# A change to a kernel

A Trainium2 kernel in Tile for eight cores. Each change is traced through the code before it is run; then its result is given, and at the end why.

## The reference

~~~python
import numpy as np
import jax
import jax.numpy as jnp
def _softmax(x, axis=-1):
    return jax.nn.softmax(x, axis=axis)
def _gelu(x):
    return jax.nn.gelu(x, approximate=True)
def _silu(x):
    return jax.nn.silu(x)
def _sigmoid(x):
    return jax.nn.sigmoid(x)
def _layernorm(x, axis=-1, eps=1e-05):
    m = jnp.mean(x, axis=axis, keepdims=True)
    v = jnp.var(x, axis=axis, keepdims=True)
    return (x - m) / jnp.sqrt(v + eps)
def _scatter_add(tgt, idx, src, axis=0):
    return tgt.at[idx].add(src)
def _segment_sum(src, seg, n):
    return jax.ops.segment_sum(src, seg, n)
kernel_name = 'mk_seq_postln_d1_jaxref_r4_ab91af'
def setup_float32(seed: int=0):
    np.random.seed(seed)
    _w = jnp.asarray
    def _L0_attn_setup():
        import jax, jax.numpy as jnp
        import numpy as np
        H, HKV, HD = (16, 4, 128)
        def _rope(x, cos, sin):
            xr = x.reshape(*x.shape[:-1], HD // 2, 2)
            a, b = (xr[..., 0], xr[..., 1])
            c = cos[None, :, None, :]
            s = sin[None, :, None, :]
            return jnp.stack([a * c - b * s, a * s + b * c], axis=-1).reshape(x.shape)
        key = jax.random.key(0)
        ks = jax.random.split(key, 5)
        B, T, C = (2, 512, 512)
        std = 0.02
        return {'x': jax.random.normal(ks[0], (B, T, C), jnp.float32), 'Wq': jax.random.normal(ks[1], (C, H * HD), jnp.float32) * std, 'bq': jnp.zeros((H * HD,), jnp.float32), 'Wk': jax.random.normal(ks[2], (C, HKV * HD), jnp.float32) * std, 'bk': jnp.zeros((HKV * HD,), jnp.float32), 'Wv': jax.random.normal(ks[3], (C, HKV * HD), jnp.float32) * std, 'bv': jnp.zeros((HKV * HD,), jnp.float32), 'Wo': jax.random.normal(ks[4], (H * HD, C), jnp.float32) * std, 'bo': jnp.zeros((C,), jnp.float32)}
    _L0_attn_in = _L0_attn_setup()
    def _L0_ffn_setup():
        import jax, jax.numpy as jnp
        import numpy as np
        TOP_K = 8
        CAPACITY = 256
        key = jax.random.key(0)
        k1, k2, k3, k4 = jax.random.split(key, 4)
        B, S, H, E, I = (2, 256, 512, 64, 192)
        hidden_states = jax.random.normal(k1, (B, S, H), dtype=jnp.float32)
        router_weight = jax.random.normal(k2, (E, H), dtype=jnp.float32) * 0.02
        gate_up_proj = jax.random.normal(k3, (E, H, 2 * I), dtype=jnp.float32) * 0.02
        down_proj = jax.random.normal(k4, (E, I, H), dtype=jnp.float32) * 0.02
        return {'hidden_states': hidden_states, 'router_weight': router_weight, 'gate_up_proj': gate_up_proj, 'down_proj': down_proj}
    _L0_ffn_in = _L0_ffn_setup()
    _d = {'L0_attn_x': _L0_attn_in['x'], 'L0_attn_Wq': _L0_attn_in['Wq'], 'L0_attn_bq': _L0_attn_in['bq'], 'L0_attn_Wk': _L0_attn_in['Wk'], 'L0_attn_bk': _L0_attn_in['bk'], 'L0_attn_Wv': _L0_attn_in['Wv'], 'L0_attn_bv': _L0_attn_in['bv'], 'L0_attn_Wo': _L0_attn_in['Wo'], 'L0_attn_bo': _L0_attn_in['bo'], 'L0_ffn_router_weight': _L0_ffn_in['router_weight'], 'L0_ffn_gate_up_proj': _L0_ffn_in['gate_up_proj'], 'L0_ffn_down_proj': _L0_ffn_in['down_proj']}
    _x0 = _d['L0_attn_x']
    _d['L0_attn_x'] = jax.random.normal(jax.random.fold_in(jax.random.key(0), 1), (1, 2048, 512), dtype=_x0.dtype)
    del _x0
    return _d
def reference_float32(L0_attn_x, L0_attn_Wq, L0_attn_bq, L0_attn_Wk, L0_attn_bk, L0_attn_Wv, L0_attn_bv, L0_attn_Wo, L0_attn_bo, L0_ffn_router_weight, L0_ffn_gate_up_proj, L0_ffn_down_proj):
    def _L0_attn_ref(x, Wq, bq, Wk, bk, Wv, bv, Wo, bo):
        import jax, jax.numpy as jnp
        import numpy as np
        H, HKV, HD = (16, 4, 128)
        def _rope(x, cos, sin):
            xr = x.reshape(*x.shape[:-1], HD // 2, 2)
            a, b = (xr[..., 0], xr[..., 1])
            c = cos[None, :, None, :]
            s = sin[None, :, None, :]
            return jnp.stack([a * c - b * s, a * s + b * c], axis=-1).reshape(x.shape)
        B, T, C = x.shape
        G = H // HKV
        q = (x @ Wq + bq).reshape(B, T, H, HD)
        k = (x @ Wk + bk).reshape(B, T, HKV, HD)
        v = (x @ Wv + bv).reshape(B, T, HKV, HD)
        theta = 1.0 / 10000.0 ** (jnp.arange(0, HD, 2, dtype=jnp.float32) / HD)
        freqs = jnp.arange(T, dtype=jnp.float32)[:, None] * theta[None, :]
        cos, sin = (jnp.cos(freqs), jnp.sin(freqs))
        q = _rope(q, cos, sin)
        k = _rope(k, cos, sin)
        q = q.transpose(0, 2, 1, 3).reshape(B, G, HKV, T, HD)
        k = k.transpose(0, 2, 1, 3)
        v = v.transpose(0, 2, 1, 3)
        scale = 1.0 / np.sqrt(H).astype(np.float32)
        scores = jnp.einsum('bgjtd,bjsd->bgjts', q, k) * scale
        mask = jnp.tril(jnp.ones((T, T), dtype=bool))
        scores = jnp.where(mask[None, None, None], scores, -jnp.inf)
        wei = jax.nn.softmax(scores, axis=-1)
        out = jnp.einsum('bgjts,bjsd->bgjtd', wei, v)
        out = out.transpose(0, 3, 1, 2, 4).reshape(B, T, H * HD)
        return out @ Wo + bo
    def _L0_ffn_ref(hidden_states, router_weight, gate_up_proj, down_proj):
        import jax, jax.numpy as jnp
        import numpy as np
        TOP_K = 8
        CAPACITY = 256
        B, S, H = hidden_states.shape
        E = router_weight.shape[0]
        K, C = (TOP_K, CAPACITY)
        x = hidden_states.reshape(-1, H)
        logits = x @ router_weight.T
        probs = jax.nn.softmax(logits, axis=-1)
        topw, topi = jax.lax.top_k(probs, K)
        topw = topw / jnp.sum(topw, axis=-1, keepdims=True)
        flat_e = topi.reshape(-1)
        oh = jax.nn.one_hot(flat_e, E, dtype=jnp.int32)
        pos = jnp.take_along_axis(jnp.cumsum(oh, axis=0), flat_e[:, None], axis=1)[:, 0] - 1
        x_rep = jnp.repeat(x, K, axis=0)
        xe = jnp.zeros((E, C, H), x.dtype).at[flat_e, pos].set(x_rep, mode='drop')
        gu = jnp.einsum('ech,ehf->ecf', xe, gate_up_proj)
        g, u = jnp.split(gu, 2, axis=-1)
        h = jax.nn.silu(g) * u
        ye = jnp.einsum('eci,eih->ech', h, down_proj)
        valid = pos < C
        y_flat = jnp.where(valid[:, None], ye[flat_e, jnp.minimum(pos, C - 1)], 0.0)
        y = jnp.sum(y_flat.reshape(-1, K, H) * topw.reshape(-1, K)[..., None], axis=1)
        return y.reshape(B, S, H)
    x = L0_attn_x
    x = _layernorm(x + _L0_attn_ref(x, L0_attn_Wq, L0_attn_bq, L0_attn_Wk, L0_attn_bk, L0_attn_Wv, L0_attn_bv, L0_attn_Wo, L0_attn_bo), axis=-1)
    x = _layernorm(x + _L0_ffn_ref(x, L0_ffn_router_weight, L0_ffn_gate_up_proj, L0_ffn_down_proj), axis=-1)
    return x
_drawn_inputs = setup_float32
def setup_float32(seed=0):
    import zlib
    import numpy as np
    out = dict(_drawn_inputs(seed))
    spreads = {'L0_attn_bq': (0.0, 0.8),
     'L0_attn_bk': (0.0, 0.8),
     'L0_attn_bv': (0.0, 0.1),
     'L0_attn_bo': (0.0, 0.1)}
    factors = {'L0_attn_Wq': 3.572,
     'L0_attn_Wk': 3.514,
     'L0_ffn_router_weight': 5.471,
     'L0_ffn_gate_up_proj': 4.936,
     'L0_ffn_down_proj': 4.934}
    for name, (base, spread) in spreads.items():
        noise = np.random.default_rng([zlib.crc32(name.encode()), seed]).standard_normal(out[name].shape)
        drawn = base * np.exp(spread * noise) if base else spread * noise
        out[name] = jnp.asarray(drawn.astype(out[name].dtype))
    for name, factor in factors.items():
        out[name] = (out[name] * factor).astype(out[name].dtype)
    return out
def setup_inputs():
    return {k: jnp.asarray(v).astype(jnp.bfloat16) for k, v in setup_float32(0).items()}
def reference(**inputs):
    out = reference_float32(**{k: v.astype(jnp.float32) for k, v in inputs.items()})
    return jax.tree.map(lambda v: v.astype(jnp.bfloat16), out)
~~~

## The kernel

This version passes the check below. Parts that the changes do not touch are left out, as marked.

~~~python
import contextlib
import ml_dtypes
import numpy as np
import concourse.bass as bass
from concourse import mybir
BF = mybir.dt.bfloat16
F32 = mybir.dt.float32
I32 = mybir.dt.int32
U32 = mybir.dt.uint32
FR = mybir.dt.float32r
KM = 64.0
LMIN, LMAX = 1e-30, 1e30
A = mybir.ActivationFunctionType
O = mybir.AluOpType
X = mybir.AxisListType.X
G8 = [list(range(8))]
T, C, NB = 2048, 512, 16
def input_shard_spec():
    return {
        "L0_attn_Wk": (None, ("core_a", "core_b")),
        "L0_attn_bk": (("core_a", "core_b"),),
        "L0_attn_Wv": (None, ("core_a", "core_b")),
        "L0_attn_bv": (("core_a", "core_b"),),
        "L0_attn_Wq": (None, "hbm"),
        "L0_attn_bq": ("hbm",),
        "L0_ffn_gate_up_proj": (("core_a", "core_b", "hbm"), None, None),
        "L0_ffn_down_proj": (("core_a", "core_b", "hbm"), None, None),
    }
CONST = {}
def _consts():
    bf = ml_dtypes.bfloat16
    p = np.arange(128)
    cols = {}
    cols["ident"] = np.eye(128)
    cols["ustrict"] = (p[:, None] < p[None, :]).astype(float)
    cols["ones"] = np.ones((128, 128))
    cols["iota1"] = np.tile(np.repeat(np.arange(16.0), 8)[None], (128, 1))
    cols["iota2"] = np.tile(np.repeat(np.arange(16.0) + 1, 8)[None], (128, 1))
    cols["diag"] = (p[:, None] % 8 == np.arange(8)[None]).astype(float)
    cols["diagx"] = np.tile(cols["diag"], (1, 48))
    cols["diag16"] = (p[:, None] // 16 == np.arange(8)[None]).astype(float)
    cols["delta"] = (p[:, None] // 8 == np.arange(16)[None]).astype(float)
    cols["bidx"] = np.tile(np.repeat(np.arange(16.0) + 1, 8)[None], (128, 1))
# ... lines 44 to 62 left out
def kernel(tc, ins, outs):
# ... lines 64 to 70 left out
    x1_d = nc.dram_tensor("x1_d", [T, C], BF)
    y_d = [nc.dram_tensor(f"y{k}_d", [T + 128, C], BF) for k in range(2)]
    env = (off, packed, c_packed, c_pf, c_tab, c_idf, pid, x1_d, y_d)
    unsafe = _run(tc, ins, outs, env, False)
    with tc.If(unsafe > 0):
        _run(tc, ins, outs, env, True)
def _run(tc, ins, outs, env, safe):
    nc = tc.nc
# ... lines 79 to 81 left out
    with tc.sbuf_pool(name="cst", bufs=1) as cst, tc.sbuf_pool(name="wk", bufs=2) as wk:
        def T1(shape, dt, name, tag=None):
            return cst.tile(shape, dt, name=name, tag=tag or name)
        cp = T1([128, packed.shape[1]], BF, "cp")
        nc.scalar.dma_start(out=cp[:, 0:128], in_=c_packed[:, 0:128])
        x_sb = T1([128, NB, C], BF, "x_sb", tag="big0")
        xv = x_d.rearrange("(b p) c -> p b c", p=128)
        tab_sb = T1([128, 4, 2, 512], F32, "tab_sb", tag="big1")
        def cc(k):
            return cp[:, off[k][0]:off[k][0] + off[k][1]]
        ident = cc("ident")
        j = pid // 2
        wq = T1([128, 4, 2, 128], BF, "wq")
# ... lines 95 to 105 left out
        def load_x(i):
            nc.sync.dma_start(out=x_sb[:, 4 * i:4 * i + 4, :], in_=xv[:, 4 * i:4 * i + 4, :])
        def load_tab(i):
            nc.sync.dma_start(out=tab_sb[:, i], in_=c_tab[128 * i:128 * i + 128, :].rearrange("p (s t) -> p s t", s=2))
        warm = T1([128, 1], F32, "warm")
        nc.vector.memset(warm[:], 0.0)
        nc.scalar.activation(warm[:], warm[:], A.Exp)
        for h in range(2):
            nc.sync.dma_start(out=x_sb[:, 2 * h:2 * h + 2, :], in_=xv[:, 2 * h:2 * h + 2, :])
# ... lines 115 to 122 left out
        nc.sync.dma_start(out=wv_sb[:], in_=ins["L0_attn_Wv"].rearrange("(p a) n -> p a n", a=4))
        nc.sync.dma_start(out=cp[:, 128:], in_=c_packed[:, 128:])
        bqkf = T1([128, 3], F32, "bqkf")
        nc.gpsimd.tensor_scalar(bqkf[:, 2:3], bqk[:, 2:3], KM, None, op0=O.mult)
# ... lines 127 to 139 left out
        def late_loads():
            wov = ins["L0_attn_Wo"].rearrange("(h p) n -> p h n", p=128)
            for h in range(0, 16, 4):
                nc.vector.tensor_copy(wo[:, h:h + 4, 0:1], xT[:, 0:4, 512:513])
                nc.gpsimd.dma_start(out=wo[:, h:h + 4, :], in_=wov[:, h:h + 4, :])
        def zero_y():
            nc.vector.tensor_scalar(zt[:], xT[:, 0, 512:1024], 0.0, None, op0=O.mult)
            for k in range(2):
                nc.sync.dma_start(out=y_d[k][:, :].rearrange("(a p) c -> p a c", p=128), in_=zt[:].unsqueeze(1).to_broadcast([128, 17, C]))
# ... lines 149 to 154 left out
        nc.vector.memset(ones32[:], 1.0)
        onesr = T1([128, 128], FR, "onesr")
        nc.vector.tensor_copy(onesr[:], ones32[:])
        idr = T1([128, 128], FR, "idr")
        nc.vector.tensor_copy(idr[:], idf[:])
# ... lines 160 to 162 left out
        D = T1([128, 2, 3, 16], F32, "D")
# ... lines 164 to 178 left out
        SWAP = [i ^ 1 for i in range(32)]
        with tc.psum_pool(name="psS", bufs=2) as psS, tc.psum_pool(name="psV", bufs=2) as psV, tc.psum_pool(name="psM", bufs=1) as psM:
            cnt = [0]
            def alt():
                cnt[0] += 1
                return "mi" if cnt[0] % 2 else "mj"
            def transpose_x(g):
                ps = psM.tile([128, 4, 256], BF, name="ps", tag=alt())
                for bb in range(2):
                    for a in range(4):
                        nc.tensor.transpose(ps[:, a, bb * 128:bb * 128 + 128], x_sb[:, 2 * g + bb, :].rearrange("p (q a) -> p a q", a=4)[:, a, :], ident)
                if g == 1:
                    nc.vector.tensor_copy(xT[:, :, g * 256:g * 256 + 256], ps[:])
                else:
                    nc.scalar.copy(xT[:, :, g * 256:g * 256 + 256], ps[:])
            def proj(n, s):
                ps = psM.tile([128, 512], F32, name="ps", tag=alt())
                for a in range(4):
                    w = wq[:, a, s, :] if s < 2 else wk_sb[:, a, :]
                    nc.tensor.matmul(ps[:], lhsT=w, rhs=xT[:, a, n * 512:n * 512 + 512], start=(a == 0), stop=(a == 3))
                raw = at.tile([128, 512], F32, name="raw")
                nc.scalar.activation(raw[:], ps[:], A.Identity, bias=bqkf[:, s:s + 1], scale=1.0 if s < 2 else KM)
                sw = at.tile([128, 512], F32, name="sw")
                nc.vector.stream_shuffle(sw[:].bitcast(U32), raw[:].bitcast(U32), SWAP)
                rope_eng = nc.vector if n == 0 else nc.gpsimd
                rope_eng.tensor_tensor(out=raw[:], in0=raw[:], in1=tab_sb[:, n, 0], op=O.mult)
                nc.vector.tensor_tensor(out=sw[:], in0=sw[:], in1=tab_sb[:, n, 1], op=O.mult)
                rope_eng.tensor_tensor(out=raw[:], in0=raw[:], in1=sw[:], op=O.add)
                if s < 2:
                    aa = at.tile([128, 2, 512], FR, name="aa", bufs=4)
# ... lines 209 to 212 left out
                nc.scalar.activation(b1, raw[:], A.Copy, scale=1.0 / KM)
                nc.vector.scalar_tensor_tensor(kk[:, 1, n * 512:n * 512 + 512], b1, -(KM - 1.0), raw[:], op0=O.mult, op1=O.add)
            def projv(n):
                ps = psM.tile([128, 4, 128], F32, name="ps", tag=alt())
                for t in range(4):
                    for a in range(4):
                        nc.tensor.matmul(ps[:, t, :], lhsT=xT[:, a, n * 512 + t * 128:n * 512 + t * 128 + 128], rhs=wv_sb[:, a, :], start=(a == 0), stop=False)
                    nc.tensor.matmul(ps[:, t, :], lhsT=cc("ones")[0:1, :], rhs=bv[0:1, :], start=False, stop=True)
                nc.scalar.copy(vr[:, 4 * n:4 * n + 4, :], ps[:])
            pin = [False]
            def in_order(ins):
                return tc.keep_in_program_order(ins) if pin[0] else ins
            def mm(*a, **k):
                return in_order(nc.tensor.matmul(*a, **k))
            def trp(*a, **k):
                return in_order(nc.tensor.transpose(*a, **k))
            class Block:
                def __init__(self, n, i):
                    self.n, self.i, self.ng = n, i, 2 * n + 2
                    self.groups = [(4 * n, 4 * n + 1), (4 * n + 2, 4 * n + 3)] + [(2 * g, 2 * g + 1) for g in range(2 * n)]
                    self.pool_g = {0: [], 1: [], 2: [3], 3: [3, 5]}[n]
                    self.p = {}
                def rowmax(self):
                    n, aa = self.n, st[self.n, self.i]
                    mt = at.tile([128, 4, 4], F32, name="mt", bufs=1)
                    for t in range(4):
                        for c in range(n + 1):
                            s = psS.tile([128, 2, 512], F32, name="s")
                            w = 512 if c < n else 128 * t + 128
                            for u in range(2):
                                mm(s[:, 0, 0:w], lhsT=aa[:, u, t * 128:t * 128 + 128], rhs=kk[:, u, c * 512:c * 512 + w], start=(u == 0), stop=(u == 1 and c < n), skip_group_check=True)
                            if c == n:
                                mm(s[:, 0, w - 128:w], lhsT=cc("neg"), rhs=ident, start=False, stop=True, skip_group_check=True)
                            nc.vector.tensor_reduce(out=mt[:, t, c:c + 1], in_=s[:, 0, 0:w], axis=X, op=O.max)
                    mq = at.tile([128, 4], F32, name="mq", bufs=1)
                    nc.vector.tensor_reduce(out=mq[:], in_=mt[:, :, 0:n + 1], axis=X, op=O.max)
                    ps = psM.tile([1, 4, 128], F32, name="ps", tag="mj")
                    for t in range(4):
                        mm(ps[:, t, :], lhsT=mq[:, t:t + 1], rhs=idf[:], start=True, stop=True, skip_group_check=True)
                    self.mrow = wk.tile([1, 512], FR, name="mrow", bufs=2)
                    nc.vector.tensor_scalar(self.mrow[:], ps[:].rearrange("p t q -> p (t q)"), -1.0, None, op0=O.mult)
                def scores(self, g):
                    n = self.n
                    aa = st[n, self.i]
                    if safe and g == 0:
                        self.rowmax()
                    s = psS.tile([128, 2, 512], F32, name="s")
                    p = at.tile([128, 2, 512], FR, name="p", bufs=4)
                    for jj, kc in enumerate(self.groups[g]):
                        lo = max(0, kc - 4 * n) * 128
                        for u in range(2):
                            mm(s[:, jj, lo:512], lhsT=kk[:, u, kc * 128:kc * 128 + 128], rhs=aa[:, u, lo:512], start=(u == 0), stop=(u == 1 and kc < 4 * n and not safe), skip_group_check=True)
                        if safe:
                            mm(s[:, jj, lo:512], lhsT=onesr[0:1, :], rhs=self.mrow[0:1, lo:512], start=False, stop=(kc < 4 * n), skip_group_check=True)
                        if kc >= 4 * n:
                            mm(s[:, jj, lo:lo + 128], lhsT=ident, rhs=cc("neg"), start=False, stop=True, skip_group_check=True)
                    if g >= 2:
                        nc.scalar.activation(p[:], s[:], A.Exp, scale=0.25)
                    else:
                        for jj, kc in enumerate(self.groups[g]):
                            lo = (kc - 4 * n) * 128
                            nc.scalar.activation(p[:, jj, lo:512], s[:, jj, lo:512], A.Exp, scale=0.25)
                    self.p[g] = p
                def pv_(self, g):
                    n, ng = self.n, self.ng
                    p = self.p.pop(g)
                    if g == 0:
                        self.pv = psV.tile([128, 512], F32, name="pv")
                        self.acc = at.tile([128, 2, 512], F32, name="acc", tag="acc", bufs=2)
                        self.accr = at.tile([128, 512], FR, name="accr")
                        nc.vector.memset(self.acc[:, 1, 0:128], 0.0)
                    pv, acc = self.pv, self.acc
                    for jj, kc in enumerate(self.groups[g]):
                        lo = max(0, kc - 4 * n) * 128
                        mm(pv[:, lo:512], lhsT=vr[:, kc, :], rhs=p[:, jj, lo:512], start=(g == 0 and jj == 0), stop=(g == ng - 1 and jj == 1), skip_group_check=True)
                    if g == 0:
                        nc.vector.tensor_copy(acc[:, 0, :], p[:, 0, :])
                        nc.vector.tensor_copy(acc[:, 1, 128:512], p[:, 1, 128:512])
                    elif g == 1:
                        nc.vector.tensor_tensor(out=acc[:, 0, 256:512], in0=acc[:, 0, 256:512], in1=p[:, 0, 256:512], op=O.add)
                        nc.vector.tensor_tensor(out=acc[:, 1, 384:512], in0=acc[:, 1, 384:512], in1=p[:, 1, 384:512], op=O.add)
                    elif g in self.pool_g:
                        one = len(self.pool_g) == 1
                        if one or g == self.pool_g[1]:
                            self.accp = at.tile([128, 512], FR, name="accp", tag="raw")
                        tp = self.accp if one else at.tile([128, 512], F32, name="tp", tag="sw")
                        tc.keep_in_program_order(nc.gpsimd.tensor_tensor(out=tp[:], in0=p[:, 0], in1=p[:, 1], op=O.add))
                        if not one and g == self.pool_g[1]:
                            tc.keep_in_program_order(nc.gpsimd.tensor_tensor(out=self.accp[:], in0=self.tp[:], in1=tp[:], op=O.add))
                        self.tp = tp
                    else:
                        nc.vector.tensor_tensor(out=acc[:], in0=acc[:], in1=p[:], op=O.add)
                    if g == ng - 1:
                        nc.vector.tensor_tensor(out=self.accr[:], in0=acc[:, 0], in1=acc[:, 1], op=O.add)
                def fin1(self):
                    lp = psM.tile([128, 4, 2], F32, name="mi")
                    for t in range(4):
                        mm(lp[:, t, :], lhsT=self.accr[:, t * 128:t * 128 + 128], rhs=onesr[:, 0:2], start=True, stop=not self.pool_g)
                        if self.pool_g:
                            mm(lp[:, t, :], lhsT=self.accp[:, t * 128:t * 128 + 128], rhs=onesr[:, 0:2], start=False, stop=True)
                    def in_range():
                        okt = at.tile([128, 4], F32, name="okt")
                        okb = oks[:, 16 * self.i + 4 * self.n:16 * self.i + 4 * self.n + 4].unsqueeze(2)
                        nc.vector.tensor_scalar(okt[:].unsqueeze(2), lp[:, :, 0:1], LMIN, None, op0=O.is_gt)
                        nc.vector.scalar_tensor_tensor(okb, lp[:, :, 0:1], LMAX, okt[:].unsqueeze(2), op0=O.is_lt, op1=O.mult)
                    last = (self.n, self.i) == (3, 1)
                    if not safe and not last:
                        in_range()
                    rl = at.tile([128, 4], FR, name="rl", bufs=2)
                    with nc.allow_low_precision(reason="the broadcast matmul reads f32r"):
                        nc.vector.reciprocal(rl[:].unsqueeze(2), lp[:, :, 0:1])
                    if not safe and last:
                        in_range()
                    self.rl = rl
                def fin2(self):
                    n, i = self.n, self.i
                    if (n // 2, i) not in osend:
                        osend[n // 2, i] = T1([128, 8, 128], FR, f"osend{n // 2}{i}", tag=f"osend{i}")
                    os = osend[n // 2, i]
                    lb = psM.tile([128, 512], F32, name="mi")
                    for t in range(4):
                        mm(lb[:, t * 128:t * 128 + 128], lhsT=self.rl[:, t:t + 1].to_broadcast([128, 128]), rhs=idr[:], start=True, stop=True)
                    ls = at.tile([128, 512], F32, name="ls", tag="raw")
                    nc.scalar.copy(ls[:], lb[:])
                    nc.vector.tensor_tensor(out=os[:, (4 * n) % 8:(4 * n) % 8 + 4, :], in0=self.pv[:].rearrange("p (t q) -> p t q", t=4), in1=ls[:].rearrange("p (t q) -> p t q", t=4), op=O.mult)
            def setup_misc():
                ps = psM.tile([128, 4, 64], BF, name="ps", tag="mj")
                for a in range(4):
                    trp(ps[:, a, :], rw[:, a * 128:a * 128 + 128], ident[0:64, 0:64])
                nc.vector.tensor_copy(wrT[:], ps[:])
                ps = psM.tile([128, 64], F32, name="ps", tag="mj")
                for a in range(4):
                    mm(ps[:], lhsT=ones32[:], rhs=wrT[:, a, :], start=(a == 0), stop=(a == 3))
                nc.vector.tensor_copy(wsum[:], ps[:])
                nc.gpsimd.tensor_tensor(out=xb[:], in0=xo[:], in1=bo[:].unsqueeze(1).to_broadcast([128, 2, C]), op=O.add)
            def ln_stats(src, pool):
                bs = pool.tile([128, 6], F32, name="bst")
                nc.vector.bn_stats(bs[:], src)
                mv = pool.tile([128, 2], F32, name="bmv")
                nc.vector.bn_aggr(mv[:], bs[:])
                rs = pool.tile([128, 1], F32, name="brs")
                nc.vector.tensor_scalar(mv[:, 1:2], mv[:, 1:2], 1e-5, None, op0=O.add)
                nc.gpsimd.tensor_tensor(out=rs[:], in0=mv[:, 1:2], in1=mhalf[:], op=O.pow)
                return mv, rs
            def exch_start(c, i):
                orv = T1([128, 8, 128], FR, f"orecv{c}{i}", tag=f"orecv{i}")
                cm = tc.collective(replica_groups=G8, shared_outs=[orv[:]], sems=1)
                col = cm.__enter__()
                inc = col.remote_dma_broadcast_einops(orv[:], osend[c, i][:], remote_sem=col.sems[0], rearrange="R p S f -> S p R f")
                osend[c, i, "r"] = orv
                st["cm"] = (cm, col, inc, orv)
            def exch_end():
                cm, col, inc, orv = st.pop("cm")
                col.wait_inc(col.sems[0], inc, acquire=[orv[:]])
                cm.__exit__(None, None, None)
            def oproj(c, i):
                orv = osend[c, i, "r"]
                ps = psM.tile([128, 512], F32, name="ps", tag="mj")
                for r in range(8):
                    h = 8 * (r % 2) + 4 * i + r // 2
                    mm(ps[:], lhsT=orv[:, r, :], rhs=wo[:, h, :], start=(r == 0), stop=(r == 7))
                xp = xb[:, c, :]
                nc.vector.tensor_tensor(out=xp, in0=ps[:], in1=xb[:, c, :], op=O.add)
            def gather_x1(c, col, xdst):
                return col.remote_dma_broadcast_einops(xdst, x1b[:, c, :], remote_sem=col.sems[1], repeat="R p f -> S (R p) f")
            def post(c):
                z = xb[:, c, :]
                ps = psM.tile([128, 4, 128], F32, name="ps", tag="mj")
                for a in range(4):
                    trp(ps[:, a, :], z[:, a * 128:a * 128 + 128], idf[:])
                zT = at.tile([128, 2, 4, 128], F32, name="zT", tag="aa", bufs=4)
                nc.scalar.copy(zT[:, 0], ps[:])
                mv, rs = ln_stats(z, wk)
                nm = wk.tile([128, 1], F32, name="nm")
                nc.vector.tensor_scalar(nm[:], mv[:, 0:1], -1.0, None, op0=O.mult)
                nc.vector.tensor_scalar(z, z, mv[:, 0:1], rs[:], op0=O.subtract, op1=O.mult)
                nc.scalar.copy(x1b[:, c, :], z)
                xdst = x1_d[c * 1024:(c + 1) * 1024, :]
                cm = tc.collective(replica_groups=G8, shared_outs=[mrecv[:, c], xdst], sems=2)
                col = cm.__enter__()
                inc1 = None if c == 1 else gather_x1(c, col, xdst)
                st["pc"] = (cm, col, inc1, xdst, zT, nm, rs)
            def post2(c):
                cm, col, inc1, xdst, zT, nm, rs = st["pc"]
                if c == 1:
                    okm = wk.tile([128, 1], F32, name="okm")
                    nc.vector.tensor_reduce(out=okm[:], in_=oks[:], axis=X, op=O.min)
                    nc.vector.tensor_copy(msend[:, 1, :, 16:17], okm[:].unsqueeze(1).to_broadcast([128, 8, 1]))
                psl = psM.tile([128, 64], F32, name="ps", tag="mj")
                for a in range(4):
                    mm(psl[:], lhsT=zT[:, 0, a, :], rhs=wrT[:, a, :], start=(a == 0), stop=(a == 3))
                lg = wk.tile([128, 64], F32, name="lg")
                nc.vector.scalar_tensor_tensor(lg[:], wsum[:], nm[:], psl[:], op0=O.mult, op1=O.add)
                mx = wk.tile([128, 8], F32, name="mx")
                nc.vector.max(mx[:], lg[:])
                rep_ = wk.tile([128, 64], F32, name="rep")
                nc.vector.match_replace(rep_[:], mx[:], lg[:], -3.0e38)
                nmx = wk.tile([128, 1], F32, name="nmx")
                nc.vector.tensor_scalar(nmx[:], mx[:, 0:1], -1.0, rs[:], op0=O.mult, op1=O.mult)
                ex_ = wk.tile([128, 64], F32, name="ex")
                nc.scalar.activation(ex_[:], lg[:], A.Exp, bias=nmx[:], scale=rs[:])
                msk = wk.tile([128, 64], F32, name="msk")
                nc.vector.tensor_tensor(out=msk[:], in0=rep_[:], in1=lg[:], op=O.not_equal)
                nc.vector.tensor_copy(msend[:, c, :, 0:8], msk[:].rearrange("p (s e) -> p s e", s=8))
                sm = wk.tile([128, 1], F32, name="sm")
                wex = wk.tile([128, 64], F32, name="wex")
                nc.vector.scalar_tensor_tensor(wex[:], ex_[:], 1.0, msk[:], op0=O.mult, op1=O.mult, accum_out=sm[:])
                rsm = wk.tile([128, 1], F32, name="rsm")
                nc.vector.reciprocal(rsm[:], sm[:])
                nc.vector.tensor_scalar(msend[:, c, :, 8:16], wex[:].rearrange("p (s e) -> p s e", s=8), rsm[:], None, op0=O.mult)
                inc0 = col.remote_dma_broadcast_einops(mrecv[:, c], msend[:, c], remote_sem=col.sems[0], rearrange="R p S f -> S p R f")
                if c == 1:
                    inc1 = gather_x1(c, col, xdst)
                st["pc"] = (cm, col, inc1, xdst, inc0)
            def post3(c):
                cm, col, inc1, xdst, inc0 = st.pop("pc")
                col.wait_inc(col.sems[0], inc0, acquire=[mrecv[:, c]])
                st["pc"] = (cm, col, inc1, xdst)
                if c == 0:
                    post4()
            def post4():
                cm, col, inc1, xdst = st.pop("pc")
                col.wait_inc(col.sems[1], inc1, acquire=[xdst])
                cm.__exit__(None, None, None)
            def route(c):
                psP = psM.tile([128, 8, 8], F32, name="ps", tag="mj")
                mk = mrecv[:, c, :, 0:8]
                mm(psP[:], lhsT=cc("ustrict"), rhs=mk, start=True, stop=False, skip_group_check=True)
                if c == 1:
                    mm(psP[:], lhsT=cc("ones"), rhs=m0[:].unsqueeze(1).to_broadcast([128, 8, 8]), start=False, stop=False, skip_group_check=True)
                for d in range(1, 8):
                    mm(psP[:, d:8, :], lhsT=cc("ones"), rhs=mk[:, 0:8 - d, :], start=False, stop=(d == 7), skip_group_check=True)
                pi = wk.tile([128, 64], I32, name="pi")
                nc.vector.tensor_copy(pi[:], psP[:].rearrange("p b e -> p (b e)"))
                ii = wk.tile([128, 64], I32, name="ii")
                nc.vector.tensor_single_scalar(ii[:], pi[:], 15, O.bitwise_and)
                ji = wk.tile([128, 64], I32, name="ji")
                nc.vector.tensor_single_scalar(ji[:], pi[:], 4, O.arith_shift_right)
                ib = wk.tile([128, 64], BF, name="ib")
                nc.scalar.copy(ib[:], ii[:])
                jb = wk.tile([128, 64], BF, name="jb")
                nc.vector.scalar_tensor_tensor(jb[:].rearrange("p (b e) -> p b e", b=8), ji[:].rearrange("p (b e) -> p b e", b=8), 1.0, mk, op0=O.add, op1=O.mult)
                RO = T1([128, 8, 8, 128], BF, f"RO{c}", tag="big0")
                R, ohi, occ = RO[:, 0:3], RO[:, 3], RO[:, 4]
                def v4(ap):
                    return ap.rearrange("p b (j e) -> p b j e", e=8)
                def bc(ap):
                    return ap.rearrange("p (b e) -> p b e", e=8).unsqueeze(2).to_broadcast([128, 8, 16, 8])
                def cb(k):
                    return cc(k).rearrange("p (j e) -> p j e", e=8).unsqueeze(1).to_broadcast([128, 8, 16, 8])
                nc.vector.tensor_tensor(out=v4(occ), in0=bc(jb[:]), in1=cb("iota2"), op=O.is_equal)
                nc.vector.tensor_tensor(out=v4(ohi), in0=bc(ib[:]), in1=cb("iota1"), op=O.is_equal)
                nc.vector.tensor_scalar(R[:, 0], occ, pfs[:, 0:1], None, op0=O.mult)
                nc.vector.tensor_tensor(out=v4(R[:, 1]), in0=v4(occ), in1=bc(cc("bidx")[:, 64 * c:64 * c + 64]), op=O.mult)
                nc.vector.tensor_tensor(out=v4(R[:, 2]), in0=v4(occ), in1=mrecv[:, c, :, 8:16].unsqueeze(2).to_broadcast([128, 8, 16, 8]), op=O.mult)
                st["RO"] = (R, ohi)
                if c == 0:
                    nc.vector.tensor_reduce(out=m0f[:], in_=mk.rearrange("p b e -> p e b"), axis=X, op=O.add)
                    nc.vector.tensor_copy(m0[:], m0f[:])
            def route2(c):
                R, ohi = st.pop("RO")
                psD = psM.tile([128, 3, 128], F32, name="ps", tag="mj")
                Dm = wk.tile([128, 3, 16, 8], F32, name="Dm", tag="DL", bufs=1)
                for q0, q1 in ((0, 2), (2, 3)):
                    if q0 == 2 and c == 1:
                        slots(0, 32)
                    for b in range(8):
                        mm(psD[:, q0:q1], lhsT=ohi[:, b], rhs=R[:, q0:q1, b, :], start=(b == 0 and q0 == 0), stop=(b == 7), skip_group_check=True)
                    dm = nc.vector.tensor_tensor(out=Dm[:, q0:q1].rearrange("p q j e -> p (q j e)"), in0=psD[:, q0:q1].rearrange("p q n -> p (q n)"), in1=cc("diagx")[:, 0:128 * (q1 - q0)], op=O.mult)
                    if c == 1 and q0 == 2:
                        tc.keep_in_program_order(dm)
                    nc.vector.tensor_reduce(out=D[:, c, q0:q1], in_=Dm[:, q0:q1], axis=X, op=O.add)
            def load_experts(part):
                if part == 0:
                    wgu1 = T1([128, 4, 4, 384], BF, "wgu1", tag="big1")
                    wd = T1([128, 2, 8, C], BF, "wd", tag="big2")
                    st["wgu"], st["wd"] = [None, wgu1], wd
                    for k in range(2):
                        nc.sync.dma_start(out=wd[64 - 64 * k:128 - 64 * k, 0], in_=ins["L0_ffn_down_proj"][:, 64 * k:64 * k + 64, :].rearrange("e p f -> p e f"))
                    nc.sync.dma_start(out=wd[64:128, 1], in_=ins["L0_ffn_down_proj"][:, 128:192, :].rearrange("e p f -> p e f"))
                else:
                    st["wgu"][0] = T1([128, 4, 4, 384], BF, "wgu0", tag="kk")
                for e in range(4):
                    nc.sync.dma_start(out=st["wgu"][1 - part][:, e], in_=ins["L0_ffn_gate_up_proj"][e + 4 - 4 * part].rearrange("(a p) f -> p a f", p=128))
            st = {}
            st_n = []
            def prj(n, i):
                st[n, i] = proj(n, i)
                st_n.append((n, i))
            def trans(n):
                transpose_x(2 * n)
                transpose_x(2 * n + 1)
            blocks = [Block(n, i) for n in range(4) for i in range(2)]
            steps = [(b, g) for b in blocks for g in range(b.ng)]
            hooks = {}
            def at_step(t, *fns):
                for fn in fns:
                    hooks.setdefault(t, []).append(fn)
            first = {}
            for t, (b, g) in enumerate(steps):
                if g == 0:
                    first[b.n, b.i] = t
                if g == b.ng - 1 and t < len(steps) - 1:
                    at_step(t + 1, b.fin1)
                    at_step(t + (2 if b.n == 0 else 3), b.fin2)
            at_step(0, lambda: trans(1), lambda: proj(1, 2))
            at_step(1, lambda: prj(1, 0), lambda: projv(1), late_loads)
# ... lines 520 to 542 left out
            proj(0, 2)
            prj(0, 0)
            projv(0)
            prj(0, 1)
            for t in range(2):
                steps[t][0].scores(steps[t][1])
            for t, (b, g) in enumerate(steps):
                pin[0] = t >= 12
                if t + 2 < len(steps):
                    steps[t + 2][0].scores(steps[t + 2][1])
                b.pv_(g)
                for fn in hooks.pop(t, []):
                    fn()
            assert not hooks, hooks
            blocks[-1].fin1()
            blocks[-1].fin2()
            exch_start(1, 1)
            oproj(1, 0)
            exch_end()
            load_experts(1)
            oproj(1, 1)
            post(1)
            post2(1)
            post3(1)
            L = T1([128, 48, 16], BF, "L", tag="osend0")
            Ds = wk.tile([128, 48], F32, name="Ds")
            psI = psM.tile([128, 3, 8, 2], F32, name="ps", tag="mi")
            idxg = T1([128, 8, 2], I32, "idxg")
            idxs = T1([128, 8, 2], I32, "idxs")
            wS = T1([128, 8, 2], F32, "wS")
            I3 = wk.tile([128, 3, 16], F32, name="I3")
            def slots(k0, k1):
                nc.vector.tensor_tensor(out=Ds[:, k0:k1], in0=D[:, 0].rearrange("p q j -> p (q j)")[:, k0:k1], in1=D[:, 1].rearrange("p q j -> p (q j)")[:, k0:k1], op=O.add)
                nc.vector.tensor_tensor(out=L[:, k0:k1], in0=Ds[:, k0:k1].unsqueeze(2).to_broadcast([128, k1 - k0, 16]), in1=cc("delta").unsqueeze(1).to_broadcast([128, k1 - k0, 16]), op=O.mult)
                for q in range(k0 // 16, k1 // 16):
                    for jh in range(2):
                        mm(psI[:, q, :, jh], lhsT=L[:, q * 16 + jh * 8:q * 16 + jh * 8 + 8, :].rearrange("p j i -> p (j i)"), rhs=cc("diag"), start=True, stop=True, skip_group_check=True)
                nc.vector.tensor_copy(I3[:, k0 // 16:k1 // 16], psI[:, k0 // 16:k1 // 16].rearrange("p q e h -> p q (e h)"))
                if k0 == 0:
                    b0 = wk.tile([128, 16], F32, name="b0")
                    nc.vector.tensor_scalar(b0[:], I3[:, 1, :], 1.0, 0.0, op0=O.subtract, op1=O.max)
                    nc.vector.scalar_tensor_tensor(idxg[:].rearrange("p e h -> p (e h)"), b0[:], 128.0, I3[:, 0, :], op0=O.mult, op1=O.add)
                    t2 = wk.tile([128, 16], F32, name="t2")
                    nc.vector.tensor_scalar(t2[:], I3[:, 1, :], 0.5, pfs[:, 1:2], op0=O.is_lt, op1=O.mult)
                    nc.vector.tensor_tensor(out=t2[:], in0=t2[:], in1=I3[:, 0, :], op=O.add)
                    nc.vector.scalar_tensor_tensor(idxs[:].rearrange("p e h -> p (e h)"), b0[:], 128.0, t2[:], op0=O.mult, op1=O.add)
            route(1)
            route2(1)
            post4()
            slots(32, 48)
            nc.vector.tensor_copy(wS[:].rearrange("p e h -> p (e h)"), I3[:, 2, :])
            psf = psM.tile([128, 8], F32, name="ps", tag="mi")
            mm(psf[:], lhsT=cc("ones"), rhs=mrecv[:, 1, :, 16:17].rearrange("p r o -> p (r o)"), start=True, stop=True)
            okc = wk.tile([128, 1], F32, name="okc")
            nc.vector.tensor_reduce(out=okc[:], in_=psf[:], axis=X, op=O.add)
            nc.vector.tensor_scalar(unsafe[:], okc[:], 1023.5, None, op0=O.is_lt)
        es.close()
        ex = es.enter_context(tc.sbuf_pool(name="ex", bufs=2))
        oall = ex.tile([128, 2, 8, C], BF, name="oall", bufs=1)
        yr = [None, None]
        incs = {}
        def send_y(k, c, f0, f1, sem):
            col = st["ycol"]
            with tc.issue_after(st["scatter"].ins):
                incs[sem] = col.remote_dma_broadcast_einops(yr[k][:, c, :, f0:f1], y_d[k][c * 1024:(c + 1) * 1024, f0:f1], remote_sem=col.sems[sem], rearrange="R (S p) f -> S p R f")
        with tc.psum_pool(name="psE", bufs=2) as psE:
            order = (4, 5, 6, 7, 0, 1, 2, 3)
            xgs = {}
            def gather(ei):
                for jh in range(2):
                    xg = ex.tile([128, C], BF, name="xg", bufs=10)
                    nc.gpsimd.indirect_dma_start(out=xg[:], out_offset=None, in_=x1_d[:, :], in_offset=bass.IndirectOffsetOnAxis(ap=idxg[:, order[ei], jh:jh + 1].bitcast(U32), axis=0))
                    xgs[ei, jh] = xg
            for ei in range(4):
                gather(ei)
            for ei, e in enumerate(order):
                yk = 1 if ei in (1, 3, 5, 6, 7) else 0
                if ei == 4 and not safe:
                    st["flag"] = nc.values_load(unsafe[0:1, 0:1], min_val=0, max_val=1)
                xeT = ex.tile([128, 4, 256], BF, name="xeT")
                pst = psE.tile([128, 4, 256], BF, name="pst")
                for jh in range(2):
                    xg = xgs[ei, jh]
                    for a in range(4):
                        nc.tensor.transpose(pst[:, a, jh * 128:jh * 128 + 128], xg[:, a * 128:a * 128 + 128], ident)
                nc.vector.tensor_copy(xeT[:], pst[:])
                pg0 = psE.tile([128, 2, 256], F32, name="pg0")
                pg1 = psE.tile([128, 256], F32, name="pg1")
                w = st["wgu"][e // 4][:, e % 4]
                for dst, f in ((pg0[:, 0, :], 0), (pg0[:, 1, :], 128), (pg1[:], 256)):
                    for a in range(4):
                        nc.tensor.matmul(dst, lhsT=w[:, a, f:f + 128], rhs=xeT[:, a, :], start=(a == 0), stop=(a == 3))
                hs = ex.tile([128, 2, 256], BF, name="hs")
                h0 = ex.tile([128, 256], BF, name="h0")
                h1 = ex.tile([128, 256], BF, name="h1")
# ... lines 638 to 643 left out
                for jh in range(2):
                    py = psE.tile([128, C], F32, name="py")
                    nc.tensor.matmul(py[:], lhsT=h0[:, jh * 128:jh * 128 + 128], rhs=st["wd"][:, 0, e, :], start=True, stop=False)
                    nc.tensor.matmul(py[:], lhsT=h1[64:128, jh * 128:jh * 128 + 128], rhs=st["wd"][64:128, 1, e, :], start=False, stop=True)
                    ys = ex.tile([128, C], BF, name="ys", bufs=8)
                    nc.scalar.activation(ys[:], py[:], A.Copy, scale=wS[:, e, jh:jh + 1])
                    sc = nc.gpsimd.indirect_dma_start(out=y_d[yk][:, :], out_offset=bass.IndirectOffsetOnAxis(ap=idxs[:, e, jh:jh + 1].bitcast(U32), axis=0), in_=ys[:], in_offset=None, compute_op=O.add)
                    st["scatter"] = sc
                    if jh == 0:
                        sc0 = sc
                    else:
                        tc.declare_no_dep(sc.ins, sc0.ins, reason="slots of one expert hold different tokens; empty slots go to a trash row each")
                if ei + 4 < 8:
                    gather(ei + 4)
                if ei == 5:
                    yr[0] = T1([128, 2, 8, C], BF, "yr0", tag="big1")
                    yr[1] = T1([128, 2, 8, C], BF, "yr1", tag="big0")
                    ycm = tc.collective(replica_groups=G8, shared_outs=[yr[0][:], yr[1][:], oall[:]], sems=10)
                    st["ycol"] = ycm.__enter__()
                    send_y(0, 0, 0, 256, 0)
                elif ei == 6:
                    send_y(0, 0, 256, 512, 1)
                elif ei == 7:
                    send_y(0, 1, 0, 256, 2)
                    send_y(0, 1, 256, 512, 3)
# ... lines 669 to 671 left out
        with tc.psum_pool(name="psF", bufs=1) as psF:
            ob = ex.tile([128, 2, C], BF, name="ob")
            psy = [psF.tile([128, C], F32, name=f"psy{c}") for c in range(2)]
            col = st["ycol"]
            for c in range(2):
                nc.tensor.matmul(psy[c][:], lhsT=idf[:], rhs=x1[:, c, :], start=True, stop=False, skip_group_check=True)
            for k in range(2):
                for c in range(2):
                    ps = psy[c]
                    for h in range(2):
# ... lines 682 to 684 left out
                        for r in range(8):
                            nc.tensor.matmul(ps[:, fs], lhsT=ident, rhs=yr[k][:, c, r, fs], start=False, stop=(k == 1 and r == 7), skip_group_check=True)
                    if k == 0:
                        continue
# ... lines 689 to 695 left out
            for c in range(2):
                eng = nc.sync if c == 0 else nc.scalar
                eng.dma_start(out=out_d[c * 1024:(c + 1) * 1024, :].rearrange("(r p) f -> p r f", p=128), in_=oall[:, c])
        es.close()
        if safe:
            return None
        return st["flag"]
~~~

## The check

Each version is built for the chip and then run in the instruction-level simulator with its race detector on. The run must end, and the outputs must be finite and agree with the reference within bounds. A version can fail by a data race, a semaphore race, a deadlock, NaN or inf, wrong values, a read of memory that it has not written, or a refusal by the build. The simulator fills memory that was never written with NaN and refuses most reads of bytes that still belong to an earlier tile. Tile gives a tile its slot at its first write; tiles of one tag take their slots in the order in which the code first writes them, while other ready work may be reordered; a deadlock over slots is found when the kernel is built. The race detector takes semaphore waits and drains, with what follows from them, as order. Queue order serves between TensorE's matmuls and transposes, except in the row-tile case below; on another engine it does not order a compute instruction's write after an earlier compute instruction's read, whatever the distance. It also counts as data races, when nothing orders them, two engines on one PSUM bank and 32-partition quadrant, reads included; two matmuls from different row tiles of one tiling mode into one bank and quadrant; and two Pool instructions in which different Q7 cores both read or both write the same 16 partitions, the cores being counted from each operand's start partition. A wait on an engine's compute instruction covers its earlier compute instructions. Most reads of SBUF or PSUM bytes last written under another tensor's name are refused, padding included.

## Change 1, to the kernel above

~~~diff
--- before.py
+++ after.py
@@ -275,6 +275,10 @@
                     self.p[g] = p
                 def pv_(self, g):
                     n, ng = self.n, self.ng
+                    last = (n, self.i) == (3, 1)
+                    if last and g == ng - 1:
+                        self.pl = self.p[g]
+                        self.sums()
                     p = self.p.pop(g)
                     if g == 0:
                         self.pv = psV.tile([128, 512], F32, name="pv")
@@ -300,16 +304,24 @@
                         if not one and g == self.pool_g[1]:
                             tc.keep_in_program_order(nc.gpsimd.tensor_tensor(out=self.accp[:], in0=self.tp[:], in1=tp[:], op=O.add))
                         self.tp = tp
+                    elif not (last and g == ng - 1):
+                        nc.vector.tensor_tensor(out=acc[:], in0=acc[:], in1=p[:], op=O.add)
+                    if g == (ng - 2 if last else ng - 1):
+                        nc.vector.tensor_tensor(out=self.accr[:], in0=acc[:, 0], in1=acc[:, 1], op=O.add)
+                def sums(self):
+                    self.lp = psM.tile([128, 4, 2], F32, name="mi")
+                    for t in range(4):
+                        mm(self.lp[:, t, :], lhsT=self.accr[:, t * 128:t * 128 + 128], rhs=onesr[:, 0:2], start=True, stop=not self.pool_g, skip_group_check=True)
+                        if self.pool_g:
+                            mm(self.lp[:, t, :], lhsT=self.accp[:, t * 128:t * 128 + 128], rhs=onesr[:, 0:2], start=False, stop=(self.n, self.i) != (3, 1), skip_group_check=True)
+                def fin1(self):
+                    if (self.n, self.i) == (3, 1):
+                        for t in range(4):
+                            for h in range(2):
+                                mm(self.lp[:, t, :], lhsT=self.pl[:, h, t * 128:t * 128 + 128], rhs=onesr[:, 0:2], start=False, stop=(h == 1), skip_group_check=True)
                     else:
-                        nc.vector.tensor_tensor(out=acc[:], in0=acc[:], in1=p[:], op=O.add)
-                    if g == ng - 1:
-                        nc.vector.tensor_tensor(out=self.accr[:], in0=acc[:, 0], in1=acc[:, 1], op=O.add)
-                def fin1(self):
-                    lp = psM.tile([128, 4, 2], F32, name="mi")
-                    for t in range(4):
-                        mm(lp[:, t, :], lhsT=self.accr[:, t * 128:t * 128 + 128], rhs=onesr[:, 0:2], start=True, stop=not self.pool_g)
-                        if self.pool_g:
-                            mm(lp[:, t, :], lhsT=self.accp[:, t * 128:t * 128 + 128], rhs=onesr[:, 0:2], start=False, stop=True)
+                        self.sums()
+                    lp = self.lp
                     def in_range():
                         okt = at.tile([128, 4], F32, name="okt")
                         okb = oks[:, 16 * self.i + 4 * self.n:16 * self.i + 4 * self.n + 4].unsqueeze(2)
~~~

### Trace

1. The hunks, in the diff's order.
   - `pv_` head: for block (3,1) and `g == ng - 1`, keeps `self.pl = self.p[g]` and calls `self.sums()`. This touches tag `mi` of `psM` (bufs=1, one bank).
   - `pv_` tail: the last group no longer goes into `acc` for (3,1), and `accr` is written one group earlier.
   - `sums`: the former matmuls into `lp`, now `self.lp`, with `skip_group_check=True`. For (3,1) the `accp` matmul has `stop=False`.
   - `fin1`: for (3,1), eight matmuls with `start=False` add `self.pl` onto `self.lp`. Other blocks call `sums` there.

2. Branch structure in `pv_`. Block (3,1) has n=3, ng=8, and groups (12,13), (14,15), (0,1), (2,3), (4,5), (6,7), (8,9), (10,11).
   - g=0 and g=1 seed `acc`.
   - g=2, 4 and 6 add to `acc` on VectorE.
   - g=3 and g=5 go to Pool, since `pool_g` is [3, 5].
   - g=7 matches no branch, as `not (last and g == ng - 1)` is false.
   - `accr` is written at g=6, after the g=6 addition.

   So `accr` plus `accp` covers groups 0 to 6 and `pl` covers group 7. The split of the sum is complete.

3. Is every operand of `sums` written before it? It is called at g=7. `accr` was written at g=6 and `accp` at g=5, under the same tile objects. `self.p[7]` was set by `scores(7)` two steps earlier. For g>=2 the line `nc.scalar.activation(p[:], s[:], A.Exp, scale=0.25)` fills both halves, so every column of `self.pl[:, h, ...]` is written. This closes.

4. Does `pl` lose its slot? Tag `p` has bufs=4, and group 7 of block (3,1) is the last `scores` of the run. No later `p` tile is allocated, and the slot's release waits for every accessor, including those in `fin1`. This closes.

5. Other blocks. For n=0, ng=2, g=1 takes the `elif g == 1` branch and then writes `accr`. `pool_g` is empty, so `stop=True` falls on the single matmul. For n=1, n=2 and (3,0), `accr` is written at ng-1 and `fin1` calls `sums`. Each t is a complete group (start, then the optional `accp` addition) before the next t starts. A later `start=True` clears bits and not data, so reading `lp` afterwards is right.

6. Slot `mi` for block (3,1). `self.lp` is first written in the last step's `pv_` and last read in the final `fin1`. Between them lie the pv matmuls, which use `psV`, and any hooks at step 39. There are 2·(2+4+6+8)=40 steps. Block (3,0) ends at step 31, so its `fin1` is at 32 and its `fin2` at 34, well before. A step 39 hook that takes `mi` would wait on a tile whose last reader comes later. The hook lines 520 to 542 are left out, so that is not decided. Of the printed helpers, `route`, `route2`, `oproj`, `post` and `setup_misc` use `mj`.

7. Bank contents across `sums` and `fin1` for (3,1). `self.lp` is [128, 4, 2] F32, 32 bytes per partition in one 2 KiB bank, written over all four quadrants. The Trainium skill's PSUM page states that a matmul with `first_mm` clears the has_written bits of the whole bank on the quadrants it writes, whichever bytes it writes. By hand:
   - t=0: `accr` with `start=True` clears the bank's bits, writes columns 0-1 and sets their bits. `accp` with `start=False` adds.
   - t=1: `start=True` clears all bits, columns 0-1 included, and sets 2-3. `accp` adds.
   - t=2: clears all, sets 4-5.
   - t=3: clears all, sets 6-7. `accp` adds.

   After `sums`, the data of all eight columns is right, but only columns 6-7 have their bits set.

8. Does something set those bits again before `fin1`? The pv matmuls between write `pv` in `psV`, another live tile and therefore another bank. VectorE and ScalarE writes do not touch the bits. Nothing in the printed code writes `self.lp` in between. `pin[0]` is true from step 12, so `mm` keeps program order, and TensorE writes land in issue order. The state from step 7 holds on every schedule.

9. `fin1` for (3,1).
   - t=0, h=0: `start=False`, bits of columns 0-1 clear, so the output overwrites `accr`+`accp`. h=1 then finds the bits set and adds.
   - t=1 and t=2: the same in columns 2-3 and 4-5.
   - t=3: bits set, both additions correct.

   So for t=0, 1, 2 `lp` holds only the exponential sum over key blocks 10 and 11. The keys of blocks 0 to 9 and the diagonal blocks are lost. `skip_group_check=True` on these calls silences a complaint about the group.

10. Size of the effect. `rl` is the reciprocal of `lp`, and `fin2` multiplies the full `pv` by it. Queries 1536 to 1919 in the i=1 head of each core get a numerator over all 13 to 15 visible key blocks with a denominator over 2. The factor is about 7 for even weights and varies by row. That is 384 of 2048 tokens and half their heads, feeding `oproj`, LayerNorm and the router. It cannot hide within a bound.

11. Could it show first as NaN or inf? The denominator is a sum of 256 positive exponentials, so its reciprocal is finite in ordinary ranges. If it fell outside LMIN..LMAX, `in_range` would raise the unsafe flag. The safe `_run` uses the same `sums` and `fin1`, so its denominators lose the same terms.

12. Races on `lp`. All writers are TensorE with K=128 full rows, so no row tiles differ. The VectorE readers come after `fin1`'s matmuls through tile dependencies, and `fin2`'s `lb` takes the slot after them. This closes.

13. Weighing. The lost partial sums are certain on every schedule. A slot deadlock would need an unseen hook at step 39 to take `mi`. The forecast is that the kernel builds, runs to the end without a race, and returns finite outputs that are wrong in rows 1536 to 1919.

Verdict before the run: it gives wrong values (chance of passing: 3 in 100).

### Result

The version gave wrong values.

~~~text
AssertionError: relative error 6.071404e-01 > 2e-2
assert 0.6071404116409926 < 0.02
~~~

## Trying a fix

Steps 7 and 9 found this fault: the relative error 6.071404e-01 against 2e-2 comes from `start=True` at every `t` in `sums`. For block (3,1) only `t == 0` may clear the bank, because `fin1` still adds to all four column pairs.

~~~diff
--- before.py
+++ after.py
@@ -312,5 +312,5 @@
                     self.lp = psM.tile([128, 4, 2], F32, name="mi")
                     for t in range(4):
-                        mm(self.lp[:, t, :], lhsT=self.accr[:, t * 128:t * 128 + 128], rhs=onesr[:, 0:2], start=True, stop=not self.pool_g, skip_group_check=True)
+                        mm(self.lp[:, t, :], lhsT=self.accr[:, t * 128:t * 128 + 128], rhs=onesr[:, 0:2], start=(t == 0 or (self.n, self.i) != (3, 1)), stop=not self.pool_g, skip_group_check=True)
                         if self.pool_g:
                             mm(self.lp[:, t, :], lhsT=self.accp[:, t * 128:t * 128 + 128], rhs=onesr[:, 0:2], start=False, stop=(self.n, self.i) != (3, 1), skip_group_check=True)
~~~

For block (3,1) the first matmul clears the bank, and the later `accr` matmuls overwrite columns whose bits are clear and set them. All eight columns then accumulate in `fin1`. The patch relies on `t == 0` being issued first, which `pin[0]` ensures; earlier blocks keep `start=True`. No tile or semaphore is added. The failed run reached its comparison, so a build refusal or deadlock is unlikely; a second value error remains the small risk. Chance of passing: 94 in 100.

The patched version passed the check.

The run confirms the patch within the simulator's bounds; the patched version was not run on a chip. It cures the fault: in block (3,1) one matmul clears the bank, and all eight columns keep their partial sums for `fin1`. The early `sums` and the late addition of `self.pl` stay, so no part of the change is given up. The patch adds no wait.

## Why change 1 failed

The rule comes from the Trainium skill's PSUM page: a `start=True` matmul clears the `has_written` bits of its whole bank on the quadrants it writes, leaving the data. Before the change, `fin1` finished each `t`, the `accp` addition included, before the next start, so no cleared column was added to again. A chip would give wrong values too: the page reports the overwrite as measured on trn2, with no error raised.

The trace in hindsight. Steps 7 and 9 decided it, and both hold; step 9's remark that `skip_group_check=True` silences a complaint about the group is an assumption that no run shown tests. Step 6 left open a slot deadlock through hooks in left-out lines; the failing run reached the value comparison, so none occurred. The patched version still holds `mi` from the last `pv_` to the final `fin1`, and it passed. It also rests on the program order of step 8: the `t == 0` start has to be issued before the other three, and `mm` keeps it there because `pin[0]` is true.

To carry over. When a change leaves several accumulation groups open in one PSUM bank and adds to them later with `start=False`, check which columns' bits survive the last `start=True` in that bank and quadrant.
